# A change to a kernel

A Trainium2 kernel in Tile for eight cores. Each change is traced through the code before it is run; then its result is given, and at the end why.

## The reference

~~~python
import numpy as np
import jax
import jax.numpy as jnp
def _softmax(x, axis=-1):
    return jax.nn.softmax(x, axis=axis)
def _gelu(x):
    return jax.nn.gelu(x, approximate=True)
def _silu(x):
    return jax.nn.silu(x)
def _sigmoid(x):
    return jax.nn.sigmoid(x)
def _layernorm(x, axis=-1, eps=1e-05):
    m = jnp.mean(x, axis=axis, keepdims=True)
    v = jnp.var(x, axis=axis, keepdims=True)
    return (x - m) / jnp.sqrt(v + eps)
def _scatter_add(tgt, idx, src, axis=0):
    return tgt.at[idx].add(src)
def _segment_sum(src, seg, n):
    return jax.ops.segment_sum(src, seg, n)
kernel_name = 'mk_flamingo_gated_d1_seqx_r8_ab13e3'
def setup_float32(seed: int=0):
    np.random.seed(seed)
    _w = jnp.asarray
    def _rec_inputs():
        import jax
        import jax.numpy as jnp
        _rk = jax.random.key(0)
        x = 0.0002417 + 0.9998 * jax.random.normal(jax.random.fold_in(_rk, 1), (16, 64, 128), jnp.float32)
        _lenS = 64 - jax.random.randint(jax.random.fold_in(_rk, 7), (16,), 0, max(1, 64 // 4) + 1, jnp.int32)
        _lenS2 = 64 - jax.random.randint(jax.random.fold_in(_rk, 8), (16,), 0, max(1, 64 // 4) + 1, jnp.int32)
        _ctx_1024P = jax.random.normal(jax.random.fold_in(_rk, 11), (16, 16, 128), jnp.float32)
        _ctx_1024c = jax.random.dirichlet(jax.random.fold_in(_rk, 511), 0.3 * jnp.ones((16,), jnp.float32), (16, 64))
        _ctx_1024t = jnp.einsum('bsk,bkd->bsd', _ctx_1024c, _ctx_1024P)
        _ctx_1024t = _ctx_1024t * jax.lax.rsqrt(jnp.mean(jnp.square(_ctx_1024t)) + 1e-12) * 0.953939
        ctx_1024 = 7.22013e-05 + 1.00017 * (_ctx_1024t + 0.3 * jax.random.normal(jax.random.fold_in(_rk, 611), (16, 64, 128), jnp.float32))
        _g = jax.random.normal(jax.random.fold_in(_rk, 9001), (2, 1), jnp.float32)
        _g = jnp.sign(_g) * jnp.maximum(jnp.abs(_g), 1.0) + (_g == 0) * 1.0
        g_xattn = _g[0]
        g_ffn = _g[1]
        return (x, ctx_1024, g_xattn, g_ffn)
    x, ctx_1024, g_xattn, g_ffn = _rec_inputs()
    def _L0_xattn_setup():
        import jax, jax.numpy as jnp
        import numpy as np
        D_MODEL = 128
        B, S = (4, 256)
        key = jax.random.key(0)
        ks = jax.random.split(key, 10)
        s = 1.0 / np.sqrt(D_MODEL)
        return {'k': jax.random.normal(ks[0], (B, S, D_MODEL), jnp.float32), 'v': jax.random.normal(ks[1], (B, S, D_MODEL), jnp.float32), 'q': jax.random.normal(ks[2], (B, S, D_MODEL), jnp.float32), 'Wk': jax.random.normal(ks[3], (D_MODEL, D_MODEL), jnp.float32) * s, 'Wv': jax.random.normal(ks[4], (D_MODEL, D_MODEL), jnp.float32) * s, 'bv': jnp.zeros((D_MODEL,), jnp.float32), 'Wq': jax.random.normal(ks[5], (D_MODEL, D_MODEL), jnp.float32) * s, 'bq': jnp.zeros((D_MODEL,), jnp.float32), 'Wo': jax.random.normal(ks[6], (D_MODEL, D_MODEL), jnp.float32) * s, 'bo': jnp.zeros((D_MODEL,), jnp.float32)}
    _L0_xattn_all = _L0_xattn_setup()
    _L0_xattn_in = {k: v for k, v in _L0_xattn_all.items() if k in ('Wk', 'Wv', 'bv', 'Wq', 'bq', 'Wo', 'bo')}
    del _L0_xattn_all
    def _L0_ffn_setup():
        import jax, jax.numpy as jnp
        import numpy as np
        NUM_EXPERTS = 8
        TOP_K = 2
        key = jax.random.key(0)
        ks = jax.random.split(key, 6)
        B, S, D, F = (2, 256, 128, 512)
        E = NUM_EXPERTS
        sd = 1.0 / np.sqrt(D)
        sf = 1.0 / np.sqrt(F)
        return {'x': jax.random.normal(ks[0], (B, S, D), dtype=jnp.float32), 'gate_w': jax.random.normal(ks[1], (E, D), dtype=jnp.float32) * sd, 'w1': jax.random.uniform(ks[2], (F, E, D), dtype=jnp.float32, minval=-sd, maxval=sd), 'b1': jax.random.uniform(ks[3], (E, F), dtype=jnp.float32, minval=-sd, maxval=sd), 'w2': jax.random.uniform(ks[4], (D, E, F), dtype=jnp.float32, minval=-sf, maxval=sf), 'b2': jax.random.uniform(ks[5], (E, D), dtype=jnp.float32, minval=-sf, maxval=sf)}
    _L0_ffn_all = _L0_ffn_setup()
    _L0_ffn_in = {k: v for k, v in _L0_ffn_all.items() if k in ('gate_w', 'w1', 'b1', 'w2', 'b2')}
    del _L0_ffn_all
    return {'x': x, 'ctx_1024': ctx_1024, 'g_xattn': g_xattn, 'g_ffn': g_ffn, 'L0_xattn_Wk': _L0_xattn_in['Wk'], 'L0_xattn_Wv': _L0_xattn_in['Wv'], 'L0_xattn_bv': _L0_xattn_in['bv'], 'L0_xattn_Wq': _L0_xattn_in['Wq'], 'L0_xattn_bq': _L0_xattn_in['bq'], 'L0_xattn_Wo': _L0_xattn_in['Wo'], 'L0_xattn_bo': _L0_xattn_in['bo'], 'L0_ffn_gate_w': _L0_ffn_in['gate_w'], 'L0_ffn_w1': _L0_ffn_in['w1'], 'L0_ffn_b1': _L0_ffn_in['b1'], 'L0_ffn_w2': _L0_ffn_in['w2'], 'L0_ffn_b2': _L0_ffn_in['b2']}
def reference_float32(x, ctx_1024, g_xattn, g_ffn, L0_xattn_Wk, L0_xattn_Wv, L0_xattn_bv, L0_xattn_Wq, L0_xattn_bq, L0_xattn_Wo, L0_xattn_bo, L0_ffn_gate_w, L0_ffn_w1, L0_ffn_b1, L0_ffn_w2, L0_ffn_b2):
    import jax
    import jax.numpy as jnp
    def _L0_xattn_ref(k, v, q, Wk, Wv, bv, Wq, bq, Wo, bo):
        import jax, jax.numpy as jnp
        import numpy as np
        D_MODEL = 128
        B, S = (4, 256)
        kp = jnp.einsum('bsd,ed->bse', k, Wk)
        vp = jnp.einsum('bsd,ed->bse', v, Wv) + bv
        qp = jnp.einsum('bsd,ed->bse', q, Wq) + bq
        scale = 1.0 / jnp.sqrt(jnp.float32(kp.shape[-1]))
        scores = jnp.einsum('bqd,bkd->bqk', qp, kp) * scale
        probs = jax.nn.softmax(scores, axis=-1)
        ctx = jnp.einsum('bqk,bkd->bqd', probs, vp)
        return jnp.einsum('bqd,ed->bqe', ctx, Wo) + bo
    def _L0_ffn_ref(x, gate_w, w1, b1, w2, b2):
        import jax, jax.numpy as jnp
        import numpy as np
        NUM_EXPERTS = 8
        TOP_K = 2
        logits = jnp.einsum('bsd,ed->bse', x, gate_w)
        probs = jax.nn.softmax(logits, axis=-1)
        topk_probs, topk_idx = jax.lax.top_k(probs, TOP_K)
        oh = jax.nn.one_hot(topk_idx, NUM_EXPERTS, dtype=x.dtype)
        h = jnp.einsum('bsd,fed,bske->bskf', x, w1, oh)
        h = h + jnp.take(b1, topk_idx, axis=0)
        h = jax.nn.gelu(h)
        y = jnp.einsum('bskf,def,bske->bskd', h, w2, oh)
        y = y + jnp.take(b2, topk_idx, axis=0)
        out = jnp.sum(y * topk_probs[..., None], axis=-2)
        return out
    x = x + jnp.tanh(g_xattn[0]) * _L0_xattn_ref(ctx_1024, ctx_1024, _layernorm(x, axis=-1), L0_xattn_Wk, L0_xattn_Wv, L0_xattn_bv, L0_xattn_Wq, L0_xattn_bq, L0_xattn_Wo, L0_xattn_bo)
    x = x + jnp.tanh(g_ffn[0]) * _L0_ffn_ref(_layernorm(x, axis=-1), L0_ffn_gate_w, L0_ffn_w1, L0_ffn_b1, L0_ffn_w2, L0_ffn_b2)
    return x
_drawn_inputs = setup_float32
def setup_float32(seed=0):
    import zlib
    import numpy as np
    out = dict(_drawn_inputs(seed))
    spreads = {'L0_xattn_bv': (0.0, 0.1), 'L0_xattn_bq': (0.0, 0.39), 'L0_xattn_bo': (0.0, 0.1)}
    factors = {'L0_ffn_b1': 7.97, 'L0_ffn_b2': 5.598}
    for name, (base, spread) in spreads.items():
        noise = np.random.default_rng([zlib.crc32(name.encode()), seed]).standard_normal(out[name].shape)
        drawn = base * np.exp(spread * noise) if base else spread * noise
        out[name] = jnp.asarray(drawn.astype(out[name].dtype))
    for name, factor in factors.items():
        out[name] = (out[name] * factor).astype(out[name].dtype)
    return out
def setup_inputs():
    return {k: jnp.asarray(v).astype(jnp.bfloat16) for k, v in setup_float32(0).items()}
def reference(**inputs):
    out = reference_float32(**{k: v.astype(jnp.float32) for k, v in inputs.items()})
    return jax.tree.map(lambda v: v.astype(jnp.bfloat16), out)
~~~

## The kernel

This version passes the check below.

~~~python
from concourse import mybir
AF = mybir.ActivationFunctionType
OP = mybir.AluOpType
ET = mybir.EngineType
F32 = mybir.dt.float32
BF = mybir.dt.bfloat16
I32 = mybir.dt.int32
AX = mybir.AxisListType
E, F, D, T, C = 8, 512, 128, 128, 4
EPS = 1e-5
EXPERTS = [0, 1, 4, 5, 2, 3, 6, 7]
ORDER = """
warm:T warm:T warm:T warm:T warm:T warm:T stats:V warm:T warm:T warm:T aggr:V warm:T warm:T v1:V
xcb:V r1:P bt_p:T0 cT_p:T1 xT_p:T2 bt:S warm:T cT:V nr1:P xT:S u_p:T3 tr11:T4 sd1:P tr12:T4 ub:V
g_p:T5 oc_p:T6 xcf:P tr10:T4 gk:S c_p:T3 oc:V tr13:T4 tr22:T7 cs:V s_p:T0 bvb:P m_p:T1 th0:S tr20:T7
ttr:V tr23:T7 mT:S tr21:T7 cp1:V br_p:T2 exp:S vo_p:T5 cp2:S gwT_p:T6 mx:V snd1:P pT_p:T3 sm:V vo:S
bi0:T0 xbc:V snd2:P bi1:T1 pT:S rs0:V tbl:S gwT:V rs:V pv_p:T4 bi4:T7 xc:V bi5:T5 bi2:T2 v2:V
xfT_p:T3 s1:V r2:P xfT:S th1:S l_p:T6 hr:P xn:V top:V hb:V xnT_p:T4 mk:V xnT:V tz:S up0:T0 den:V
up1:T1 rden:V ge0:S up4:T7 ex1:V up5:T5 er:V g0:V ge1:S bi3:T3 gt:V ge4:S gT_p:T4 dn0:T6 gT:V ge5:S
dn1:T0 up2:T2 b2g_p:T1 up3:T3 ge2:S x1:V bi6:T7 bi7:T4 fo0:V ge3:S dn4:T5 fo1:V up6:T7 dn5:T1 fo4:V
ge6:S dn2:T2 fo5:V up7:T4 dn3:T6 fo2:V gea:S dn6:T3 geb:S fo3:V dna:T0 fo6:V dnb:T0 fo7:V
"""
def input_shard_spec():
    s = ("core_a", "core_b", "hbm")
    return {
        "x": (s, None, None),
        "ctx_1024": (s, None, None),
        "L0_ffn_w1": (("core_b", "hbm"), "core_a", None),
        "L0_ffn_w2": (None, "core_a", ("core_b", "hbm")),
    }
def kernel(tc, ins, outs):
    nc = tc.nc
    V, S, P, PE = nc.vector, nc.scalar, nc.gpsimd, nc.tensor
    with (
        tc.sbuf_pool(name="sb", bufs=1) as sb,
        tc.psum_pool(name="ps", bufs=1) as pp,
        tc.manual_schedule(engines={ET.PE, ET.Activation, ET.DVE, ET.Pool, ET.SP}),
    ):
        names = {}
        def t(shape, dt, name):
            names[name] = sb.tile(shape, dt, name=name)
            return names[name]
        f1 = lambda name: t([128, 1], F32, name)
        banks = [pp.tile([128, 512], F32, name=f"bank{i}") for i in range(8)]
        ps = {}
        def psum(name, bank, shape, dt=F32):
            if name not in ps:
                a = banks[bank][:] if dt == F32 else banks[bank][:].bitcast(dt)
                n = 1
                for s in shape[1:]:
                    n *= s
                a = a[0 : shape[0], 0:n]
                if len(shape) == 3:
                    a = a.rearrange("p (a b) -> p a b", b=shape[2])
                ps[name] = a
            return ps[name]
        idb = t([128, 128], BF, "idb")
        idf = t([128, 128], F32, "idf")
        cen = t([128, D + 1], BF, "cen")
        ind = t([128, C, 128], BF, "ind")
        mhalf = f1("mhalf")
        dum = f1("dum")
        x = t([T, D], BF, "x")
        cx = t([T, D], BF, "cx")
        wk = t([D, D], BF, "wk")
        wq = t([D, D], BF, "wq")
        bq = t([D, 1], BF, "bq")
        wv = t([D, D], BF, "wv")
        wo = t([D, D], BF, "wo")
        w1s = t([128, 4, D], BF, "w1s")
        w2s = t([D, 4, 128], BF, "w2s")
        gw = t([128, D], BF, "gw")
        b1 = t([128, E, 128], BF, "b1")
        b2 = t([128, D], BF, "b2")
        bv = t([D, 2], BF, "bv")
        gx = t([128, 1], BF, "gx")
        gf = t([128, 1], BF, "gf")
        gt = t([T, 128], F32, "gt")
        wm = [[t([128, 2, 128], BF, f"wm{i}{j}") for j in range(2)] for i in range(2)]
        wa = [[t([128, 8, 2, 128], BF, f"wa{i}{j}") for j in range(2)] for i in range(2)]
        every = t([128, 8, D], BF, "every")
        st = t([T, 6], F32, "st")
        mv = t([T, 2], F32, "mv")
        v1, r1, nr1, sd1 = f1("v1"), f1("r1"), f1("nr1"), f1("sd1")
        xcb = t([T, D], BF, "xcb")
        xcf = t([T, D], F32, "xcf")
        cT = t([D, T], BF, "cT")
        xT = t([D, T], BF, "xT")
        bt = t([D, D], BF, "bt")
        ub = t([D, 64], BF, "ub")
        gk = t([D, T], BF, "gk")
        cs = t([T, 64], F32, "cs")
        ns = t([T, 64], F32, "ns")
        nm = f1("nm")
        pr = t([T, 64], BF, "pr")
        oc = t([D, D + 1], BF, "oc")
        mT = t([D, D + 1], BF, "mT")
        vo = t([64, 2, D + 1], BF, "vo")
        th0, th1 = f1("th0"), f1("th1")
        sm, rs0, rs = f1("sm"), f1("rs0"), f1("rs")
        pT = t([64, T], BF, "pT")
        bvb = t([D, 2, T], BF, "bvb")
        xbc = t([T, D], F32, "xbc")
        mx = f1("mx")
        xc = t([T, D], F32, "xc")
        s1 = f1("s1")
        xsq = t([T, D], F32, "xsq")
        v2, r2, hr = f1("v2"), f1("r2"), f1("hr")
        xn = t([T, D], BF, "xn")
        xnT = t([D, T], BF, "xnT")
        xfT = t([D, T], F32, "xfT")
        gwT = t([D, E], F32, "gwT")
        top = t([T, 8], F32, "top")
        hb = f1("hb")
        mk = t([T, E], F32, "mk")
        tz = t([T, E], F32, "tz")
        den = t([T, E], F32, "den")
        rden = t([T, E], F32, "rden")
        ex1 = t([T, E], F32, "ex1")
        es, er = f1("es"), f1("er")
        g0 = t([T, E], F32, "g0")
        gT = t([128, T], BF, "gT")
        act = [t([128, C, T], BF, f"act{e}") for e in range(E)]
        acc = [t([T, D], F32, f"acc{i}") for i in range(E)]
        yo = t([T, D], BF, "yo")
        SP = nc.sync
        col = lambda n: ins[n][:].unsqueeze(1)
        bc = lambda n: ins[n][:].unsqueeze(0).to_broadcast([128, 1])
        tok = lambda n: ins[n][:, :, :].rearrange("b s d -> (b s) d")
        V.memset(idf[:], 0.0)
        V.memset(dum[:], 0.0)
        V.memset(mhalf[:], -0.5)
        V.memset(cen[:, D : D + 1], 1.0 / D)
        P.affine_select(out=idf[:], in_=idf[:], compare_op=OP.not_equal, fill=1.0, base=0, pattern=[[-1, 128]], channel_multiplier=1)
        S.activation(dum[:], dum[:], AF.Exp)
        V.memset(b1[:], 0.0)
        V.tensor_copy(idb[:], idf[:])
        V.tensor_scalar(cen[:, 0:D], idf[:], -1.0 / D, None, OP.add)
        V.memset(gw[:], 0.0)
        V.memset(b2[:], 0.0)
        V.memset(gt[:], 0.0)
        V.tensor_copy(ind[:], idf[:, 0:C].unsqueeze(2).to_broadcast([128, C, 128]))
        SP.dma_start(out=x[:], in_=tok("x"))
        SP.dma_start(out=wk[:], in_=ins["L0_xattn_Wk"][:, :])
        SP.dma_start(out=wq[:], in_=ins["L0_xattn_Wq"][:, :])
        SP.dma_start(out=w1s[:], in_=ins["L0_ffn_w1"][:, :, :])
        SP.dma_start(out=wo[:], in_=ins["L0_xattn_Wo"][:, :])
        SP.dma_start(out=w2s[:], in_=ins["L0_ffn_w2"][:, :, :])
        SP.dma_start(out=wv[:], in_=ins["L0_xattn_Wv"][:, :])
        SP.dma_start(out=gx[:], in_=bc("g_xattn"))
        SP.dma_start(out=b1[0:C, :, :], in_=ins["L0_ffn_b1"][:, :].rearrange("e (c p) -> c e p", p=128))
        SP.dma_start(out=gw[0:E, :], in_=ins["L0_ffn_gate_w"][:, :])
        SP.dma_start(out=gf[:], in_=bc("g_ffn"))
        SP.dma_start(out=b2[0:E, :], in_=ins["L0_ffn_b2"][:, :])
        P.dma_start(out=cx[:], in_=tok("ctx_1024"))
        P.dma_start(out=bq[:], in_=col("L0_xattn_bq"))
        P.dma_start(out=bv[:, 0:1], in_=col("L0_xattn_bv"))
        P.dma_start(out=bv[:, 1:2], in_=col("L0_xattn_bo"))
        halves = [slice(0, 64), slice(64, 128)]
        mm = PE.matmul
        def copy(g, out, in_):
            (S.copy if g == "S" else V.tensor_copy)(out, in_)
        step = {}
        def do(f):
            step[f.__name__] = f
        def simple(name, f):
            step[name] = f
        if True:
            simple("stats", lambda g, k: V.bn_stats(st[:], x[:]))
            simple("aggr", lambda g, k: V.bn_aggr(mv[:], st[:]))
            simple("v1", lambda g, k: V.tensor_scalar(v1[:], mv[:, 1:2], EPS, None, OP.add))
            simple("xcb", lambda g, k: V.tensor_scalar(xcb[:], x[:], mv[:, 0:1], None, OP.subtract))
            simple("r1", lambda g, k: P.tensor_tensor(r1[:], v1[:], mhalf[:], OP.pow))
            simple("nr1", lambda g, k: P.tensor_scalar(nr1[:], r1[:], -1.0, 0.0, OP.mult, OP.add))
            simple("sd1", lambda g, k: P.tensor_scalar(sd1[:], v1[:], r1[:], 1.0, OP.mult, OP.mult))
            simple("xcf", lambda g, k: P.tensor_scalar(xcf[:], x[:], mv[:, 0:1], None, OP.subtract))
            simple("bt_p", lambda g, k: mm(psum("bt", k, [D, D]), wk[:], wq[:], start=True, stop=True))
            simple("bt", lambda g, k: S.activation(bt[:], ps["bt"], AF.Copy, scale=D**-0.5))
            simple("cT_p", lambda g, k: PE.transpose(psum("cT", k, [D, T], BF), cx[:], idb[:]))
            simple("cT", lambda g, k: copy(g, cT[:], ps["cT"]))
            simple("xT_p", lambda g, k: PE.transpose(psum("xT", k, [D, T], BF), xcb[:], idb[:]))
            simple("xT", lambda g, k: copy(g, xT[:], ps["xT"]))
            simple("u_p", lambda g, k: mm(psum("cu", k, [128, 72])[:, 64:65], wk[:], bq[:], start=True, stop=True))
            simple("ub", lambda g, k: V.tensor_scalar(ub[:], ps["cu"][:, 64:65].to_broadcast([D, 64]), D**-0.5, None, OP.mult))
            simple("g_p", lambda g, k: mm(psum("g", k, [D, T]), bt[:], cT[:], start=True, stop=True))
            simple("gk", lambda g, k: copy(g, gk[:], ps["g"]))
            simple("c_p", lambda g, k: [mm(ps["cu"][q, 0:64], ub[:], cT[:, q], start=True, stop=True) for q in halves])
            simple("cs", lambda g, k: V.tensor_scalar(cs[:], ps["cu"][:, 0:64], sd1[:], None, OP.mult))
            simple("s_p", lambda g, k: [mm(psum("s", k, [T, 64])[q, :], xT[:, q], gk[:, q], start=True, stop=True) for q in halves])
            simple("ttr", lambda g, k: V.tensor_tensor_reduce(out=ns[:], in0=ps["s"], in1=cs[:], scale=nr1[:], scalar=3.0e38, op0=OP.add, op1=OP.min, accum_out=nm[:]))
            simple("exp", lambda g, k: S.activation(pr[:], ns[:], AF.Exp, scale=-1.0, bias=nm[:]))
            simple("tbl", lambda g, k: S.preload_act_table(AF.Gelu_apprx_tanh))
            simple("sm", lambda g, k: V.tensor_reduce(sm[:], pr[:], AX.X, OP.add))
            simple("th0", lambda g, k: S.activation(th0[:], gx[:], AF.Tanh))
            simple("rs0", lambda g, k: V.reciprocal(rs0[:], sm[:]))
            simple("rs", lambda g, k: V.tensor_scalar(rs[:], rs0[:], th0[:], None, OP.mult))
            simple("pT_p", lambda g, k: PE.transpose(psum("pT", k, [64, T], BF), pr[:], idb[:]))
            simple("pT", lambda g, k: copy(g, pT[:], ps["pT"]))
            simple("oc_p", lambda g, k: mm(psum("oc", k, [D, D + 1]), wo[:], cen[:], start=True, stop=True))
            simple("oc", lambda g, k: copy(g, oc[:], ps["oc"]))
            simple("m_p", lambda g, k: mm(psum("m", k, [D, D + 1]), wv[:], oc[:], start=True, stop=True))
            simple("mT", lambda g, k: copy(g, mT[:], ps["m"]))
            simple("vo_p", lambda g, k: [mm(psum("vo", k, [64, 2, D + 1])[:, b, :], cT[:, halves[b]], mT[:], start=True, stop=True) for b in range(2)])
            simple("vo", lambda g, k: copy(g, vo[:], ps["vo"]))
            simple("bvb", lambda g, k: P.tensor_copy(bvb[:], bv[:].unsqueeze(2).to_broadcast([D, 2, T])))
            def br_p(g, k):
                mm(psum("br", k, [T, D + 1]), bvb[:, 0, :], oc[:], start=True, stop=False)
                mm(ps["br"], bvb[:, 1, :], cen[:], start=False, stop=True)
            do(br_p)
            simple("xbc", lambda g, k: V.scalar_tensor_tensor(xbc[:], ps["br"][:, 0:D], th0[:], xcf[:], OP.mult, OP.add))
            simple("mx", lambda g, k: V.tensor_scalar(mx[:], ps["br"][:, D : D + 1], th0[:], mv[:, 0:1], OP.mult, OP.add))
            simple("pv_p", lambda g, k: [mm(psum("pv", k, [T, D + 1])[halves[b], :], pT[:, halves[b]], vo[:, b, :], start=True, stop=True) for b in range(2)])
            simple("xc", lambda g, k: V.scalar_tensor_tensor(xc[:], ps["pv"][:, 0:D], rs[:], xbc[:], OP.mult, OP.add))
            simple("s1", lambda g, k: V.tensor_scalar(s1[:], ps["pv"][:, D : D + 1], rs[:], mx[:], OP.mult, OP.add))
            simple("v2", lambda g, k: V.tensor_tensor_reduce(out=xsq[:], in0=xc[:], in1=xc[:], scale=1.0 / D, scalar=EPS, op0=OP.mult, op1=OP.add, accum_out=v2[:]))
            simple("r2", lambda g, k: P.tensor_tensor(r2[:], v2[:], mhalf[:], OP.pow))
            simple("hr", lambda g, k: P.tensor_scalar(hr[:], r2[:], 0.5, 0.0, OP.mult, OP.add))
            simple("xn", lambda g, k: V.tensor_scalar(xn[:], xc[:], r2[:], None, OP.mult))
            simple("xnT_p", lambda g, k: PE.transpose(psum("xnT", k, [D, T], BF), xn[:], idb[:]))
            simple("xnT", lambda g, k: copy(g, xnT[:], ps["xnT"]))
            simple("xfT_p", lambda g, k: PE.transpose(psum("xfT", k, [D, T]), xc[:], idf[:]))
            simple("xfT", lambda g, k: copy(g, xfT[:], ps["xfT"]))
            simple("gwT_p", lambda g, k: PE.transpose(psum("gwT", k, [D, 128], BF), gw[:], idb[:]))
            simple("gwT", lambda g, k: V.tensor_copy(gwT[:], ps["gwT"][:, 0:E]))
            simple("l_p", lambda g, k: mm(psum("l", k, [T, E]), xfT[:], gwT[:], start=True, stop=True))
            simple("top", lambda g, k: V.max(top[:], ps["l"]))
            simple("hb", lambda g, k: V.tensor_scalar(hb[:], top[:, 0:1], r2[:], -0.5, OP.mult, OP.mult))
            simple("mk", lambda g, k: V.tensor_scalar(mk[:], ps["l"], top[:, 1:2], None, OP.is_ge))
            simple("tz", lambda g, k: S.activation(tz[:], ps["l"], AF.Tanh, scale=hr[:], bias=hb[:]))
            simple("th1", lambda g, k: S.activation(th1[:], gf[:], AF.Tanh))
            simple("den", lambda g, k: V.tensor_scalar(den[:], tz[:], -1.0, 1.0, OP.mult, OP.add))
            simple("rden", lambda g, k: V.reciprocal(rden[:], den[:]))
            simple("ex1", lambda g, k: V.tensor_scalar(ex1[:], rden[:], 2.0, -8.0, OP.mult, OP.add, accum_out=es[:]))
            simple("er", lambda g, k: V.reciprocal(er[:], es[:]))
            simple("g0", lambda g, k: V.scalar_tensor_tensor(g0[:], ex1[:], -1.0, mk[:], OP.add, OP.mult))
            simple("gt", lambda g, k: V.tensor_scalar(gt[:, 0:E], g0[:], er[:], th1[:], OP.mult, OP.mult))
            simple("gT_p", lambda g, k: PE.transpose(psum("gT", k, [128, T]), gt[:], idf[:]))
            simple("gT", lambda g, k: copy(g, gT[:], ps["gT"]))
            simple("b2g_p", lambda g, k: mm(psum("b2g", k, [T, D]), gT[:], b2[:], start=True, stop=True))
            simple("x1", lambda g, k: V.scalar_tensor_tensor(acc[0][:], ps["b2g"], s1[:], xc[:], OP.add, OP.add))
            simple("warm", lambda g, k: mm(banks[7][:, 0:128], idb[:], idb[:], start=True, stop=True))
        for p, w in ((1, w1s), (2, w2s)):
            for c in range(4):
                simple(f"tr{p}{c}", lambda g, k, p=p, w=w, c=c: PE.transpose(psum(f"tp{p}", k, [128, 4, 128], BF)[:, c, :], w[:, c, :], idb[:]))
            def cp(g, k, p=p):
                for j in range(2):
                    d = wm[p - 1][j][:].rearrange("p c d -> p (c d)")
                    s = ps[f"tp{p}"][:, 2 * j : 2 * j + 2, :].rearrange("p c d -> p (c d)")
                    if g == "S":
                        S.copy(d.bitcast(I32), s.bitcast(I32))
                    else:
                        V.tensor_copy(d, s)
            simple(f"cp{p}", cp)
        def own(e, c):
            return 4 * (e // 4) + c, (e % 4) // 2, e % 2
        def up(g, k, e):
            for c in range(C):
                r, j, i = own(e, c)
                mm(ps[f"h{e}"][:, c, :], wa[0][j][:, r, i, :], xnT[:], start=False, stop=True, skip_group_check=True)
        def down(g, k, e, cs):
            y = psum(f"y{e}", k, [T, D])
            for c in cs:
                r, j, i = own(e, c)
                mm(y, act[e][:, c, :], wa[1][j][:, r, i, :], start=(c == 0), stop=(c == C - 1))
        def gelu(e, cs):
            S.activation(act[e][:, cs, :], ps[f"h{e}"][:, cs, :], AF.Gelu_apprx_tanh)
        for n, e in enumerate(EXPERTS):
            simple(f"bi{e}", lambda g, k, e=e: mm(psum(f"h{e}", k, [128, C, T]), b1[:, e, :], ind[:], start=True, stop=False, skip_group_check=True))
            simple(f"up{e}", lambda g, k, e=e: up(g, k, e))
            simple(f"ge{e}", lambda g, k, e=e: gelu(e, slice(0, C)))
            simple(f"dn{e}", lambda g, k, e=e: down(g, k, e, range(C)))
            nxt = yo if n == E - 1 else acc[n + 1]
            simple(f"fo{e}", lambda g, k, e=e, n=n, nxt=nxt: V.scalar_tensor_tensor(nxt[:], ps[f"y{e}"], gt[:, e : e + 1], acc[n][:], OP.mult, OP.add))
        last = EXPERTS[-1]
        simple("gea", lambda g, k: gelu(last, slice(0, 2)))
        simple("geb", lambda g, k: gelu(last, slice(2, 4)))
        simple("dna", lambda g, k: down(g, k, last, (0, 1)))
        simple("dnb", lambda g, k: down(g, k, last, (2, 3)))
        allw = [wa[0][0], wa[1][0], wa[0][1], wa[1][1]]
        with tc.collective(replica_groups=[list(range(8))], shared_outs=[w[:] for w in allw] + [every[:]], sems=5) as cc:
            def send(i, j, n):
                cc.remote_dma_broadcast_einops(
                    wa[i][j][:].rearrange("p r i f -> p r (i f)"),
                    wm[i][j][:].rearrange("p i f -> p (i f)"),
                    remote_sem=cc.sems[n],
                    repeat="R p f -> S p R f",
                )
                cc.wait_inc(cc.sems[n], 16, acquire=[wa[i][j][:]])
            def snd1(g, k):
                send(0, 0, 0)
            def snd2(g, k):
                send(1, 0, 1)
                send(0, 1, 2)
                send(1, 1, 3)
            do(snd1)
            do(snd2)
            for tok_ in ORDER.split():
                name, where = tok_.split(":")
                step[name](where[0], int(where[1:]) if where[1:] else None)
            cc.remote_dma_broadcast_einops(every[:], yo[:], remote_sem=cc.sems[4], repeat="R p f -> S p R f")
            cc.wait_inc(cc.sems[4], 16, acquire=[every[:]])
        nc.sync.dma_start(out=outs[0][:, :, :].rearrange("(r b) s d -> (b s) r d", r=8), in_=every[:])
~~~

## The check

Each version is built for the chip and then run in the instruction-level simulator with its race detector on. The run must end, and the outputs must be finite and agree with the reference within bounds. A version can fail by a data race, a semaphore race, a deadlock, NaN or inf, wrong values, a read of memory that it has not written, or a refusal by the build. The simulator fills memory that was never written with NaN and refuses most reads of bytes that still belong to an earlier tile. Tile gives a tile its slot at its first write; tiles of one tag take their slots in the order in which the code first writes them, while other ready work may be reordered; a deadlock over slots is found when the kernel is built.

## Change 1, to the kernel above

~~~diff
--- before.py
+++ after.py
@@ -10,15 +10,15 @@
 EPS = 1e-5
 EXPERTS = [0, 1, 4, 5, 2, 3, 6, 7]
 ORDER = """
-warm:T warm:T warm:T warm:T warm:T warm:T stats:V warm:T warm:T warm:T aggr:V warm:T warm:T v1:V
-xcb:V r1:P bt_p:T0 cT_p:T1 xT_p:T2 bt:S warm:T cT:V nr1:P xT:S u_p:T3 tr11:T4 sd1:P tr12:T4 ub:V
-g_p:T5 oc_p:T6 xcf:P tr10:T4 gk:S c_p:T3 oc:V tr13:T4 tr22:T7 cs:V s_p:T0 bvb:P m_p:T1 th0:S tr20:T7
-ttr:V tr23:T7 mT:S tr21:T7 cp1:V br_p:T2 exp:S vo_p:T5 cp2:S gwT_p:T6 mx:V snd1:P pT_p:T3 sm:V vo:S
-bi0:T0 xbc:V snd2:P bi1:T1 pT:S rs0:V tbl:S gwT:V rs:V pv_p:T4 bi4:T7 xc:V bi5:T5 bi2:T2 v2:V
-xfT_p:T3 s1:V r2:P xfT:S th1:S l_p:T6 hr:P xn:V top:V hb:V xnT_p:T4 mk:V xnT:V tz:S up0:T0 den:V
-up1:T1 rden:V ge0:S up4:T7 ex1:V up5:T5 er:V g0:V ge1:S bi3:T3 gt:V ge4:S gT_p:T4 dn0:T6 gT:V ge5:S
-dn1:T0 up2:T2 b2g_p:T1 up3:T3 ge2:S x1:V bi6:T7 bi7:T4 fo0:V ge3:S dn4:T5 fo1:V up6:T7 dn5:T1 fo4:V
-ge6:S dn2:T2 fo5:V up7:T4 dn3:T6 fo2:V gea:S dn6:T3 geb:S fo3:V dna:T0 fo6:V dnb:T0 fo7:V
+stats:V aggr:V v1:V xcb:V bt_p:T0 r1:P cT_p:T1 xT_p:T2 bt:S cT:V xT:S nr1:P u_p:T3 tr11:T4 tr12:T4
+sd1:P ub:V g_p:T5 oc_p:T6 xcf:P tr10:T4 gk:S c_p:T3 oc:V tr13:T4 cs:V s_p:T7 bvb:P cp1:S m_p:T0
+ttr:V tr20:T1 th0:S br_p:T2 snd1:P mT:S tr23:T1 exp:S tr21:T1 xbc:V vo_p:T5 sm:V pT_p:T6 tr22:T1
+rs0:V vo:S pT:V bi0a:T3 rs:V th1:S gwT_p:T4 cp2:S mx:V pv_p:T7 tbl:S gwT:V snd2:P bi0b:T3 xc:V
+bi1a:T0 v2:V xfT_p:T6 s1:V bi1b:T0 r2:P bi4a:T5 xfT:S bi4b:T5 hr:P l_p:T2 xn:V bi5a:T1 bi5b:T1 top:V
+xnT_p:T4 bi2a:T7 hb:V bi2b:T7 xnT:S mk:V bi3a:T6 bi3b:T6 tz:S up0:T3 up1:T0 den:V ge0:S up4:T5
+rden:V up5:T1 ex1:V bi6a:T4 ge1:S er:V bi7a:T2 g0:V up2:T7 gt:V up3:T6 ge4:S bi6b:T4 gT_p:T3 dn0:T0
+ge5:S gT:V dn1:T5 fo0:V bi7b:T2 ge2:S b2g_p:T3 up6:T4 x1:V dn4:T1 ge3:S fo1:V dn5:T0 fo4:V dn2:T7
+ge6:S fo5:V dn3:T3 fo2:V up7:T2 fo3:V dn6:T5 gea:S comb:V geb:S dna:T6 fo6:V dnb:T6 fo7:V
 """
 def input_shard_spec():
     s = ("core_a", "core_b", "hbm")
@@ -121,7 +121,7 @@
         g0 = t([T, E], F32, "g0")
         gT = t([128, T], BF, "gT")
         act = [t([128, C, T], BF, f"act{e}") for e in range(E)]
-        acc = [t([T, D], F32, f"acc{i}") for i in range(E)]
+        acc = {n: t([T, D], F32, f"acc_{n}") for n in ("x1", 0, 1, 2, 3, 4, 5, 6, "comb")}
         yo = t([T, D], BF, "yo")
         SP = nc.sync
         col = lambda n: ins[n][:].unsqueeze(1)
@@ -237,7 +237,7 @@
             simple("gT_p", lambda g, k: PE.transpose(psum("gT", k, [128, T]), gt[:], idf[:]))
             simple("gT", lambda g, k: copy(g, gT[:], ps["gT"]))
             simple("b2g_p", lambda g, k: mm(psum("b2g", k, [T, D]), gT[:], b2[:], start=True, stop=True))
-            simple("x1", lambda g, k: V.scalar_tensor_tensor(acc[0][:], ps["b2g"], s1[:], xc[:], OP.add, OP.add))
+            simple("x1", lambda g, k: V.tensor_scalar(acc["x1"][:], ps["b2g"], s1[:], None, OP.add))
             simple("warm", lambda g, k: mm(banks[7][:, 0:128], idb[:], idb[:], start=True, stop=True))
         for p, w in ((1, w1s), (2, w2s)):
             for c in range(4):
@@ -264,13 +264,16 @@
                 mm(y, act[e][:, c, :], wa[1][j][:, r, i, :], start=(c == 0), stop=(c == C - 1))
         def gelu(e, cs):
             S.activation(act[e][:, cs, :], ps[f"h{e}"][:, cs, :], AF.Gelu_apprx_tanh)
+        base = {0: xc, 4: acc[0], 2: acc[4], 1: acc["x1"], 5: acc[1], 3: acc[5], 6: acc["comb"], 7: acc[6]}
+        simple("comb", lambda g, k: V.tensor_tensor(acc["comb"][:], acc[2][:], acc[3][:], OP.add))
         for n, e in enumerate(EXPERTS):
-            simple(f"bi{e}", lambda g, k, e=e: mm(psum(f"h{e}", k, [128, C, T]), b1[:, e, :], ind[:], start=True, stop=False, skip_group_check=True))
+            for p, cc_ in (("a", slice(0, 2)), ("b", slice(2, 4))):
+                simple(f"bi{e}{p}", lambda g, k, e=e, c2=cc_: mm(psum(f"h{e}", k, [128, C, T])[:, c2, :], b1[:, e, :], ind[:, c2, :], start=True, stop=False, skip_group_check=True))
             simple(f"up{e}", lambda g, k, e=e: up(g, k, e))
             simple(f"ge{e}", lambda g, k, e=e: gelu(e, slice(0, C)))
             simple(f"dn{e}", lambda g, k, e=e: down(g, k, e, range(C)))
-            nxt = yo if n == E - 1 else acc[n + 1]
-            simple(f"fo{e}", lambda g, k, e=e, n=n, nxt=nxt: V.scalar_tensor_tensor(nxt[:], ps[f"y{e}"], gt[:, e : e + 1], acc[n][:], OP.mult, OP.add))
+            dst = yo if n == E - 1 else acc[e]
+            simple(f"fo{e}", lambda g, k, e=e, dst=dst: V.scalar_tensor_tensor(dst[:], ps[f"y{e}"], gt[:, e : e + 1], base[e][:], OP.mult, OP.add))
         last = EXPERTS[-1]
         simple("gea", lambda g, k: gelu(last, slice(0, 2)))
         simple("geb", lambda g, k: gelu(last, slice(2, 4)))
~~~

### Trace

**Step 1. The hunks.**
- `ORDER`: every `warm` goes; each `bi{e}` becomes `bi{e}a` and `bi{e}b`; `cp1`, `xnT`, `xT`, `pT`, `th1` and others change engine or place; many banks are renumbered; `comb:V` is new.
- `acc`: a list of 8 tiles becomes a dict of 9 `[128,128]` F32 tiles, 512 bytes more per partition.
- `x1`: now `b2g + s1` into `acc["x1"]`, without `xc`.
- `bi`: one 512-column matmul becomes two 256-column ones in the same bank, each with `start=True`.
- `fo`: bases come from the dict `base`; `comb` adds `acc[2]` and `acc[3]`.

**Step 2. Do the PSUM banks get a new tenant only after the old one's last reader?** By trips through the order:
- Bank 0: bt (read by `bt`), m (`mT`), h1 (`ge1`), y0 (`fo0`), y5 (`fo5`). `bi1a` stands after `mT`, `dn0` after `ge1`, `dn5` after `fo0`.
- Bank 1: cT, tp2 (`tr20`, `tr23`, `tr21`, `tr22`, then `cp2`), h5, y4. `bi5a` follows `cp2`; `dn4` follows `ge5`.
- Bank 2: xT, br (`xbc`, `mx`), l (`top`, `mk`, `tz`), h7 (`gea`, `geb`). `l_p` follows `mx`; `bi7a` follows `tz`.
- Bank 3: cu (`ub`, `cs`), h0, gT, b2g (`x1`), y3. `bi0a` follows `cs`; `gT_p` follows `ge0`; `dn3` follows `x1`.
- Bank 4: tp1 (`cp1`), gwT, xnT, h6 (`ge6`). `bi6a` follows `xnT`.
- Bank 5: g, vo, h4, y1, y6. `dn1` follows `ge4`; `dn6` follows `fo1`.
- Bank 6: oc, pT, xfT, h3, y7. `dna` follows `ge3`.
- Bank 7: s (`ttr`), pv (`xc`, `s1`), h2, y2. `bi2a` follows `s1`.

No tenant displaces an unread one in written order. How `tc.manual_schedule` places the waits is not printed; nothing printed breaks the order.

**Step 3. Does each moved read come after its write?** `cp1:S` follows `tr11`, `tr12`, `tr10`, `tr13`; `snd1` follows `cp1`, and `snd2` follows `cp2`. `xbc` needs `br`, `th0` and `xcf`, all earlier. `rs` needs `rs0` and `th0`. `pv_p` needs `pT` and `vo`, both earlier. `hb` needs `top` and `r2`; `tz` needs `hr` and `hb`. `up0` needs `xnT` and h0. All hold. `th1` now precedes `tbl`; it reads only `gf`, loaded at the start.

**Step 4. Is the new accumulation tree complete, and are its names written before use?** `fo0` = xc + e0 into `acc[0]`; `x1` = b2g + s1; `fo1` on `acc["x1"]`; `fo4` on `acc[0]`; `fo5` on `acc[1]`; `fo2` on `acc[4]`; `fo3` on `acc[5]`. `comb` follows `fo3` and adds `acc[2]` and `acc[3]`; `fo6` takes `comb`, and `fo7` takes `acc[6]` and writes `yo`, since e = 7 is n = 7. The sum is xc + s1 + b2g + all eight experts, each once. `fo0` before `x1` is harmless, because its base is `xc`. `comb` is an add of two SBUF F32 tiles on VectorE, both starting at partition 0; legal. The tree closes.

**Step 5. Removed `warm` blocks.** They wrote `banks[7][:, 0:128]`, which no step read as a value. Later tenants open with `start=True` or are transposes. Nothing depended on them.

**Step 6. Is the split bias still in place when `up` adds to it?** The lines are:

`mm(psum(f"h{e}", k, [128, C, T])[:, c2, :], b1[:, e, :], ind[:, c2, :], start=True, stop=False, skip_group_check=True)`

for `c2 = slice(0, 2)` and then `slice(2, 4)`, and

`mm(ps[f"h{e}"][:, c, :], wa[0][j][:, r, i, :], xnT[:], start=False, stop=True, skip_group_check=True)`.

The tile `h{e}` is 4 × 128 = 512 F32, exactly one 2 KiB bank. The Trainium skill's page "PSUM — Partial Sum Buffer" says a first matmul of a group clears the written-bits of the whole 2 KiB bank on every quadrant it writes, whichever columns it addresses, leaving the data. A later matmul without that flag overwrites where the bit is clear.

First expert, e = 0, bank 3:
- `bi0a`: all bits of bank 3 cleared; columns 0..255 get the bias, and their bits are set.
- `bi0b`: M is 128, so all four quadrants are cleared again, columns 0..255 included; columns 256..511 get the bias, and their bits are set.
- `up0`, c = 0, columns 0..127: bits clear, so W1·xn overwrites the bias, then the bits are set.
- `up0`, c = 1, columns 128..255: the same; bias lost.
- `up0`, c = 2 and 3: bits set; bias plus W1·xn, correct.

Middle expert, e = 2, bank 7: `bi2a`, `hb` on VectorE, `bi2b`, then `up2`. The same two chunks lose their bias. Last expert, e = 7, bank 2: `bi7a`, `up2`, `up3`, … `bi7b`, `up6`, … `up7`. The steps between write other banks, so `bi7b` still clears what `bi7a` set, before `up7`.

Could `up` have run between the halves and saved chunks 0 and 1? No: for every e, `bi{e}b` precedes `up{e}`, and the skill's TensorE page has matmuls start and complete in program order. Only the flag's mapping remains: `start` is the group's first-matmul flag, as `br_p` uses it (True, then False). `skip_group_check=True` names only a check and adds no bit. The fault stands.

**Step 7. Does it pass any other way as NaN, or stay too small to see?** Overwriting gives finite numbers, and the data left behind is written data, so no unwritten read arises. The size: b1 is uniform within ±1/√128 times 7.97, about ±0.70, rms about 0.41, against W1·xn of rms about 0.58. Half of the 512 hidden units of each expert lose it. Through w2 (uniform within ±0.044, rms 0.026) a hidden shift of roughly 0.25 over 256 units gives about 0.1 per expert output, scaled by gate and tanh(g_ffn) with |g| at least 1. The outputs of size about 1 carry errors of several hundredths, well above bf16 rounding. The bounds are not printed.

**Step 8. Builder and schedule.** The operands `[:, c2, :]` keep partition 0 and a contiguous 256 columns; legal. The 512 extra SBUF bytes are small. The semaphore numbers and collective steps are unchanged. Nothing here is met before the numeric compare.

**Step 9. Weighing.** The certain fault is step 6: every schedule with PE order as written drops the bias of chunks 0 and 1 of all eight experts. Races and unwritten reads found no footing in steps 2 and 3. The forecast is a run that ends with finite outputs that disagree with the reference; the remaining doubt lies in the unprinted bounds.

Verdict before the run: it gives wrong values (chance of passing: 5 in 100).

### Result

The version gave wrong values.

~~~text
AssertionError: relative error 3.907140e-02 > 2e-2
assert 0.03907140062510598 < 0.02
~~~

## Trying a fix

Step 6 found this fault. The relative error 3.907140e-02 against 2e-2 fits `bi{e}b`, whose second `start=True` costs chunks 0 and 1 of every `h{e}` their bias. The repair must leave one `start=True` per bank, on `bi{e}a`, and keep the split.

~~~diff
--- before.py
+++ after.py
@@ -269,5 +269,5 @@
         for n, e in enumerate(EXPERTS):
             for p, cc_ in (("a", slice(0, 2)), ("b", slice(2, 4))):
-                simple(f"bi{e}{p}", lambda g, k, e=e, c2=cc_: mm(psum(f"h{e}", k, [128, C, T])[:, c2, :], b1[:, e, :], ind[:, c2, :], start=True, stop=False, skip_group_check=True))
+                simple(f"bi{e}{p}", lambda g, k, e=e, c2=cc_: mm(psum(f"h{e}", k, [128, C, T])[:, c2, :], b1[:, e, :], ind[:, c2, :], start=(c2.start == 0), stop=False, skip_group_check=True))
             simple(f"up{e}", lambda g, k, e=e: up(g, k, e))
             simple(f"ge{e}", lambda g, k, e=e: gelu(e, slice(0, C)))
~~~

`bi{e}a` clears the bits of the whole bank and writes columns 0..255. `bi{e}b` finds the bits of columns 256..511 clear, overwrites old data there and sets them, so all four chunks of `up{e}` add to the bias. This now relies on `bi{e}a` coming first with no other tenant between the halves, which `ORDER` gives for all eight experts. The remaining risk is a second fault in the reordering that the numeric error hid; the printed order shows none. Chance of passing: 93 in 100.

The patched version passed the check.

The run confirms that with `start=True` kept only on `bi{e}a` the version ends with values within the bounds, so the one changed argument carried the failure; the patched version was not run on a chip. The patch cures the fault. It gives up no part of the change: both bias halves, the new order, the banks and the `comb` tree stay. The printed code shows no other place to mend.

## Why change 1 failed

The rule that decides is the Trainium skill's, on its page on PSUM: a first matmul clears the written-bits of the whole bank on every quadrant it writes, and a later matmul without the flag overwrites where the bit is clear. Before the change one `start=True` matmul wrote all 512 columns, so nothing cleared the bank between bias and `up`.

A chip would be harmed too: the page gives the clearing rule as measured on trn2, with wrong numbers and no error. This version on a chip: not run.

The trace in hindsight. The forecast was right, by the real cause. Step 6 decided it, and it holds.

Recounted: the bank tenants of step 2, the eight experts and three other terms of step 4, and the sizes in step 7 (0.70, 0.41, 0.58, 0.026, about 0.1) agree with the code.

Step 6 took `start` for the first-matmul flag from its use in `br_p`; the repair, which alters only that argument, bears it out. The bound left open in step 7 is 2e-2. Step 2 left the waits of `tc.manual_schedule` unprinted; the patched version keeps the same order and banks and passed, so the simulator found no fault there.

To carry over. When one PSUM write that opens an accumulation is split into column pieces within one bank and quadrant, check that no piece with `start=True` is issued between an earlier piece and a matmul that must still accumulate onto it; such a piece clears the whole bank's written-bits, and that matmul overwrites the earlier piece. Keeping `start=True` on the piece issued first alone, as here, meets this; so does finishing each piece's accumulation before the next piece opens.
